# A change to a kernel

A Trainium2 kernel in raw Bass. Each change is traced through the code before it is run; then its result is given, and at the end why.

## The inputs

From the reference program:

~~~python
kernel_name = 'mk_xattn_ffn_d4_seqx_r4_135bb7'
~~~

The reference program's inputs, by name, type and shape:

~~~text
x: float32 [16, 112, 256]
ctx_1024: float32 [16, 375, 256]
mask_BxSxS2_bk1: bool [16, 112, 375]
mask_Bx1xS2_ik0: int32 [16, 1, 375]
L0_xattn_Wk: float32 [256, 256]
L0_xattn_bk: float32 [256]
L0_xattn_Wq: float32 [256, 256]
L0_xattn_bq: float32 [256]
L0_xattn_Wc: float32 [256, 256]
L0_xattn_bc: float32 [256]
L0_ffn_Wr: float32 [256, 8]
L0_ffn_W1: float32 [8, 256, 1024]
L0_ffn_b1: float32 [8, 1024]
L0_ffn_W2: float32 [8, 1024, 256]
L0_ffn_b2: float32 [8, 256]
L1_xattn_Wq: float32 [256, 16, 64]
L1_xattn_Wk: float32 [256, 16, 64]
L1_xattn_Wv: float32 [256, 16, 64]
L1_xattn_Wo: float32 [16, 64, 256]
L1_xattn_proj: float32 [128, 64]
L1_ffn_w1: float32 [8, 256, 128]
L1_ffn_b1: float32 [8, 128]
L1_ffn_w2: float32 [8, 128, 256]
L1_ffn_b2: float32 [8, 256]
L1_ffn_centroids: float32 [8, 256]
L1_ffn_w_route: float32 [8, 256]
L2_xattn_Wq: float32 [256, 1024]
L2_xattn_Wk: float32 [256, 1024]
L2_xattn_Wv: float32 [256, 1024]
L2_xattn_Wo: float32 [1024, 256]
L2_xattn_bo: float32 [256]
L2_ffn_rw1: float32 [256, 256]
L2_ffn_rb1: float32 [256]
L2_ffn_rw2: float32 [256, 8]
L2_ffn_rb2: float32 [8]
L2_ffn_ew1: float32 [8, 256, 512]
L2_ffn_eb1: float32 [8, 512]
L2_ffn_ew2: float32 [8, 512, 256]
L2_ffn_eb2: float32 [8, 256]
L3_xattn_Wq: float32 [256, 256]
L3_xattn_bq: float32 [256]
L3_xattn_Wk: float32 [256, 256]
L3_xattn_bk: float32 [256]
L3_xattn_Wv: float32 [256, 256]
L3_xattn_bv: float32 [256]
L3_xattn_Wo: float32 [256, 256]
L3_xattn_bo: float32 [256]
L3_ffn_Wg: float32 [256, 8]
L3_ffn_bg: float32 [8]
L3_ffn_W1: float32 [8, 256, 256]
L3_ffn_b1: float32 [8, 256]
L3_ffn_W2: float32 [8, 256, 256]
L3_ffn_b2: float32 [8, 256]
~~~

## The kernel

This version passes the check below. Parts that the changes do not touch are left out, as marked.

~~~python
from contextlib import ExitStack
import numpy as np
import concourse.bass as bass
from concourse import mybir
F32 = mybir.dt.float32
F16 = mybir.dt.float16
BF16 = mybir.dt.bfloat16
U32 = mybir.dt.uint32
ALU = mybir.AluOpType
ACT = mybir.ActivationFunctionType
AX = mybir.AxisListType
B, S, D = 16, 112, 256
SK, KT, KP = 375, 3, 125
DC = D // 128
H = 16
E = 8
GT = 4
G = B // GT
GW = GT * S
LN_EPS = 1e-5
HI, LO = 0, 1
PARTS = ((LO, HI), (HI, LO), (HI, HI))
WS = 64.0
# ... lines 24 to 34 left out
    def sb(self, name, shape, dt=F32):
        return self.stack.enter_context(self.nc.sbuf_tensor(f"{self.tag}_{name}", shape, dt))
# ... lines 37 to 40 left out
    def sem(self, name):
        self.sems.append(self.nc.alloc_semaphore(f"{self.tag}_{name}"))
        return self.sems[-1]
def wait_for(eng, sem, value):
    if not isinstance(value, int) or value > 0:
# ... lines 46 to 60 stand in the diff
                pool.wait_ge(blank, 1)
                pool.affine_select(out=ident[:, :], in_=ident[:, :], compare_op=ALU.not_equal, fill=1.0,
                                   base=0, pattern=[[-1, 128]], channel_multiplier=1).then_inc(made, 1)
                pool.iota(iota8[:, :], pattern=[[1, E]], base=0, channel_multiplier=0,
                          allow_small_or_imprecise_dtypes=True).then_inc(made, 1)
def layernorm_phase(nc, tag, X, XT, ident, xn=None, fetch=None, prepare=None, prepare_act=None, kept=None):
    ACT_ROWS = 10
    with ExitStack() as st:
# ... lines 69 to 75 left out
        xn = m.sb("xn", [S, B, D]) if xn is None else xn
# ... lines 77 to 79 left out
        act_rows, dve_rows, turned, evacuated = (m.sem(n) for n in ("act_rows", "dve_rows", "turned", "evac"))
        with nc.Block() as block:
            if fetch is not None:
                @block.sync
                def _(sp):
                    fetch(sp)
            if prepare is not None:
                @block.gpsimd
                def _(pool):
                    prepare(pool)
# ... lines 90 to 93 left out
            def _(dve):
                def statistics(g):
                    for b in range(g * GT, (g + 1) * GT):
                        dve.bn_stats(stats[:, b, :], X[:, b, :]).then_inc(stats_done, 1)
                def aggregate(g):
                    dve.wait_ge(stats_done, (g + 1) * GT)
                    for b in range(g * GT, (g + 1) * GT):
                        dve.bn_aggr(mean_var[:, b, :], stats[:, b, :]).then_inc(mv_done, 1)
                def invert(g):
                    dve.wait_ge(std_done, g + 1)
                    dve.reciprocal(rstd[:, g * GT:(g + 1) * GT], std[:, g * GT:(g + 1) * GT]).then_inc(rstd_done, 1)
                def shifts(g):
                    dve.wait_ge(rstd_done, g + 1)
                    dve.scalar_tensor_tensor(shift[:, g * GT:(g + 1) * GT], mean_var[:, g * GT:(g + 1) * GT, 0], -1.0,
                                             rstd[:, g * GT:(g + 1) * GT], ALU.mult, ALU.mult).then_inc(shift_done, 1)
# ... lines 109 to 134 left out
                def root(g):
                    act.wait_ge(mv_done, (g + 1) * GT)
                    act.activation(std[:, g * GT:(g + 1) * GT], mean_var[:, g * GT:(g + 1) * GT, 1], ACT.Sqrt,
                                   bias=eps[:, 0:1]).then_inc(std_done, 1)
# ... lines 139 to 170 left out
        self.X, self.XT, self.ident, self.xn, self.banks = X, XT, ident, rows, banks
# ... lines 172 to 177 left out
        self.rstd_done, self.shift_done, self.act_rows, self.dve_rows = (
            m.sem(n) for n in ("ln_rstd", "ln_shift", "ln_act_rows", "ln_dve_rows"))
        self.turned, self.act_taken, self.dve_taken = (m.sem(n) for n in ("ln_turned", "ln_act_taken", "ln_dve_taken"))
    def begin(self, dve):
        dve.memset(self.eps[:, :], LN_EPS).then_inc(self.eps_made, 1)
    def statistics(self, dve, g):
        for b in range(g * GT, (g + 1) * GT):
            dve.bn_stats(self.stats[:, b, :], self.X[:, b, :]).then_inc(self.stats_done, 1)
    def aggregate(self, dve, g):
        dve.wait_ge(self.stats_done, (g + 1) * GT)
        for b in range(g * GT, (g + 1) * GT):
            dve.bn_aggr(self.mean_var[:, b, :], self.stats[:, b, :]).then_inc(self.mv_done, 1)
    def invert(self, dve, g):
        dve.wait_ge(self.std_done, g + 1)
        dve.reciprocal(self.rstd[:, g * GT:(g + 1) * GT], self.std[:, g * GT:(g + 1) * GT]).then_inc(self.rstd_done, 1)
    def shifts(self, dve, g):
        dve.wait_ge(self.rstd_done, g + 1)
        dve.scalar_tensor_tensor(self.shift[:, g * GT:(g + 1) * GT], self.mean_var[:, g * GT:(g + 1) * GT, 0], -1.0,
                                 self.rstd[:, g * GT:(g + 1) * GT], ALU.mult, ALU.mult).then_inc(self.shift_done, 1)
    def normalise_dve(self, dve, g):
        dve.wait_ge(self.rstd_done, g + 1)
        for b in range(g * GT, (g + 1) * GT):
            dve.tensor_scalar(self.xn[:, b, :], self.X[:, b, :], self.mean_var[:, b, 0:1], self.rstd[:, b:b + 1],
                              ALU.subtract, ALU.mult).then_inc(self.dve_rows, 1)
    def take_dve(self, dve, g, c, place):
        dve.wait_ge(self.turned, place + 1)
        dve.tensor_copy(self.XT[:, c, g * GW:(g + 1) * GW], self.banks[g][c][:, 0:GW]).then_inc(self.dve_taken, 1)
    def begin_act(self, act):
        act.wait_ge(self.eps_made, 1)
        act.activation(self.warm[:, :], self.eps[:, :], ACT.Sqrt)
    def root(self, act, g):
        act.wait_ge(self.mv_done, (g + 1) * GT)
        act.activation(self.std[:, g * GT:(g + 1) * GT], self.mean_var[:, g * GT:(g + 1) * GT, 1], ACT.Sqrt,
                       bias=self.eps[:, 0:1]).then_inc(self.std_done, 1)
    def normalise_act(self, act, g):
        act.wait_ge(self.shift_done, g + 1)
        for b in range(g * GT, (g + 1) * GT):
            act.activation(self.xn[:, b, :], self.X[:, b, :], ACT.Identity, bias=self.shift[:, b:b + 1],
                           scale=self.rstd[:, b:b + 1]).then_inc(self.act_rows, 1)
    def take_act(self, act, g, c, place):
        act.wait_ge(self.turned, place + 1)
        act.copy(self.XT[:, c, g * GW:(g + 1) * GW], self.banks[g][c][:, 0:GW]).then_inc(self.act_taken, 1)
    def turn(self, pe, g, rows_done, count):
        pe.wait_ge(rows_done, count)
        for c in range(DC):
            for t in range(GT):
                mm = pe.transpose(self.banks[g][c][:, t * S:(t + 1) * S], self.xn[:, g * GT + t, c * 128:(c + 1) * 128],
                                  self.ident[0:S, 0:S])
            mm.then_inc(self.turned, 1)
# ... lines 227 to 230 left out
        self.ctxT, self.given = ctxT, {"k": Wk, "q": Wq, "v": Wv}
        self.v = m.sb("v", [128, 2, KT, inner])
        self.w16 = {w: m.sb(f"w{w}16", [128, 2, DC, inner], F16) for w in ("q", "k", "v")}
# ... lines 234 to 238 left out
        self.w_hi, self.w_split, self.kc_hi, self.kc_split = (m.sem(n) for n in ("w_hi", "w_split", "kc_hi", "kc_split"))
    def load_context(self, sp, b):
        sp.dma_start(self.kc[:, b % 2, :, :], self.ctxT[b].rearrange("(c p) s -> p c s", p=128)).then_inc(self.kc_in[b % 2], 16)
    def fetch(self, sp):
        for w in ("k", "q", "v"):
            sp.dma_start(self.staged[w], chunked(self.given[w])).then_inc(self.w_in[w], 16)
        for b in range(2):
            self.load_context(sp, b)
# ... lines 247 to 257 left out
    def high_context(self, act, b):
        act.wait_ge(self.kc_in[b], 16)
        act.copy(self.kc16[:, b, HI, :, :], self.kc[:, b, :, :]).then_inc(self.kc_hi, 1)
# ... lines 261 to 264 left out
def wide_attention_phase(nc, tag, X, XT, ident, given, Wo, bo, mask):
    HD, NP = 64, H // 2
    C = NP
    INNER = H * HD
    TURN, WEIGH = 2, 3
    NPAIR = B * NP
    FIRST, LAST = -9, NPAIR + WEIGH + 1
# ... lines 272 to 277 left out
        found = []
# ... lines 279 to 293 left out
        found = units_at(s)
# ... lines 295 to 297 left out
    number = {unit: n for n, unit in enumerate(order)}
    keys = {unit: n for n, unit in enumerate(u for u in order if u[0] == "k")}
    values = {unit: n for n, unit in enumerate(u for u in order if u[0] == "v")}
    queries = {unit: n for n, unit in enumerate(u for u in order if u[0] == "q")}
    with ExitStack() as st:
        m = Mem(nc, st, tag)
        v, kc, kc16, kc_in, kc_hi, kc_split = given.v, given.kc, given.kc16, given.kc_in, given.kc_hi, given.kc_split
        wq16, wk16, wv16 = (given.w16[w] for w in ("q", "k", "v"))
        wo16 = m.sb("wo16", [128, 2, C, D], F16)
        bo_bc = m.sb("bo_bc", [S, D])
        k16 = m.sb("k16", [128, 2, C, SK], F16)
        q16 = m.sb("q16", [128, 2, 2, C, GW], F16)
        mask_raw = m.sb("mask_raw", [S, 2, SK], mask.dtype)
# ... lines 311 to 313 left out
        wo = q16[:, 1, :, :, :].rearrange("p z c s -> p (z c s)").bitcast(F32)[:, 0:C * D].rearrange("p (c d) -> p c d", d=D)
        rest_in = m.sem("rest_in")
        mask_in = [m.sem(f"mask_in{i}") for i in range(2)]
        x_hi, x_split = m.sem("x_hi"), m.sem("x_split")
        projected = m.sem("projected")
        emptied = [m.sem(f"emptied{i}") for i in range(2)]
        k_hi, k_done, q_hi, q_done = (m.sem(n) for n in ("k_hi", "k_done", "q_hi", "q_done"))
        mask_made, scored, least_done, exp_done = (m.sem(n) for n in ("mask_made", "scored", "least", "exp_done"))
# ... lines 322 to 339 left out
        norm = Normalised(m, X, XT, ident, space[:, 0:B * D].rearrange("s (b d) -> s b d", d=D),
                          [[s_bank[:, c, :] for c in range(DC)], [t_bank[:, c, :] for c in range(DC)], y_bank,
                           [t_bank[:, c, :] for c in range(DC)]])
        def count(unit):
            return number[unit] // 2 + 1
        with nc.Block() as block:
# ... lines 346 to 367 left out
                def split_context(b):
                    pool.wait_ge(kc_hi, b + 1)
                    pool.tensor_tensor(kc16[:, b % 2, LO, :, :], kc[:, b % 2, :, :], kc16[:, b % 2, HI, :, :],
                                       ALU.subtract).then_inc(kc_split, 1)
# ... lines 372 to 392 left out
                def high_context(b):
                    act.wait_ge(kc_in[b % 2], 16 * (b // 2 + 1))
                    if b >= 2:
                        act.wait_ge(projected, number["v", b - 2, (2, 1)] + 1)
                    act.copy(kc16[:, b % 2, HI, :, :], kc[:, b % 2, :, :]).then_inc(kc_hi, 1)
# ... lines 398 to 505 left out
                def invert(p):
                    dve.wait_ge(exp_done, 2 * p + 2)
                    dve.reciprocal(inv[:, p % 4, :], total[:, p % 4, :]).then_inc(inverted, 1)
# ... lines 509 to 589 left out
            def _(pe):
# ... lines 591 to 642 left out
                def turn(p):
# ... lines 644 to 671 left out
                for s in steps:
# ... lines 673 to 678 left out
                    if s == -2:
                        pe.wait_ge(norm.act_taken, 4)
# ... lines 681 to 683 left out
                    if 0 <= s - TURN < NPAIR:
                        turn(s - TURN)
                    for unit in units_at(s):
# ... lines 687 to 693 stand in the diff
    VW = 2 * HD
    CONST_M, CONST_MASK = 32768.0, 65504.0
    KS = 48 + (2 if mask is not None else 0)
    KM = KS + 2
    SLOTS = ((HI, HI), (LO, HI), (HI, LO))
# ... lines 699 to 712 stand in the diff
            found += [("turn_n", b, 0)] if t == TURN_N else []
            found += [("out", b, 0)] if t == OUT else []
        return [u for u in found if u[0] == "v"] + [u for u in found if u[0] != "v"]
    order = [unit for s in range(FIRST, LAST + 1) for unit in units_at(s)]
    number = {unit: n for n, unit in enumerate(order)}
# ... lines 718 to 722 left out
    earlier = {use: shared[n - 3] for n, use in enumerate(shared) if n >= 3}
    with ExitStack() as st:
        m = Mem(nc, st, tag)
        wq = m.sb("wq", [128, DC, D])
        wk = m.sb("wk", [128, DC, D])
        wo = m.sb("wo", [128, DC, D])
        bqT = m.sb("bqT", [128, 2])
        bkT = m.sb("bkT", [128, 2])
        bo_bc = m.sb("bo_bc", [S, D])
        kc = m.sb("kc", [128, 3, DC, SK])
        kc16 = m.sb("kc16", [128, 4, 2, DC, SK], F16)
        wk16 = m.sb("wk16", [128, 2, DC, D], F16)
        const = m.sb("const", [2, GW], F16)
        k = m.sb("k", [128, 4, NP, SK], F16)
        q = m.sb("q", [128, 2, NP, GW], F16)
        values = m.sb("values", [KP, 2, KT, H, VW])
        ident16 = m.sb("ident16", [S, S], F16)
        if Wv is not None:
            wv = m.sb("wv", [128, DC, D])
            wv16 = m.sb("wv16", [128, 2, DC, D], F16)
            bvT = m.sb("bvT", [128, DC])
        else:
            v_in_sb = m.sb("v_in_sb", [KP, 2, KT, D])
        if mask is not None:
# ... lines 747 to 753 stand in the diff
        k_in = [m.sem(f"k_in{i}") for i in range(4)]
# ... lines 755 to 757 left out
        mask_in, mask_made = m.sem("mask_in"), m.sem("mask_made")
        projected, emptied = m.sem("projected"), m.sem("emptied")
        high_made, low_made, v_made = m.sem("high_made"), m.sem("low_made"), m.sem("v_made")
# ... lines 761 to 804 stand in the diff
        mx = m.sb("mx", [S, 2, H])
        m16 = m.sb("m16", [S, 2, 2, 2, NP], F16)
# ... lines 807 to 811 left out
        yT = m.sb("yT", [128, DC, S])
# ... lines 813 to 818 stand in the diff
                def stack_keys(b):
                    u = b % 4
                    sp.wait_ge(low_made, raw_number["k", b, 1] + 1)
                    if b >= 4:
                        sp.wait_ge(shifted, NP * (b - 3))
                    for r in range(2):
# ... lines 825 to 827 left out
                        if mask is not None:
                            if b == 0 and r == 0:
                                sp.wait_ge(mask_made, 1)
                            sp.dma_start(k[64 * r + 48:64 * r + 50, u, :, :],
                                         mask_row[b:2 * B:B, :].unsqueeze(1).to_broadcast([2, NP, SK])).then_inc(k_in[u], 16)
                def stack_queries(g, r):
                    sp.wait_ge(low_made, raw_number["q", g, r] + 1)
                    if g >= 2:
                        sp.wait_ge(shifted, NP * GT * (g - 1))
                    for i, (part, _) in enumerate(SLOTS):
                        sp.dma_start(q[64 * r + 16 * i:64 * r + 16 * i + 16, g % 2, :, :],
                                     q_parts[:, part, r, :]).then_inc(q_in[g % 2], 16)
                def stack_maxima(b):
                    g, t = divmod(b, GT)
                    sp.wait_ge(emptied, number["m", b, 0] + 1)
# ... lines 843 to 854 stand in the diff
                            load_values(sp, b)
# ... lines 856 to 861 left out
            def _(pool):
                def split(unit):
# ... lines 864 to 873 left out
                    pool.wait_ge(emptied, number[unit] + 1)
# ... lines 875 to 877 left out
                def split_context(b):
# ... lines 879 to 894 stand in the diff
                            if b >= 2:
                                pool.wait_ge(weighed, 4 * (b - 1))
# ... lines 897 to 904 stand in the diff
                def exponentiate(p):
# ... lines 906 to 908 left out
                    act.activation(PT[:, p % 4, :, :], pair_bank[slot["turned", p]][0:KP, :, 0:KT * S],
                                   ACT.Exp).then_inc(exp_done, 1)
                def high_context(b):
                    act.wait_ge(kc_in[b % 3], 16 * (b // 3 + 1))
                    if b >= 4:
                        act.wait_ge(projected, number[("v", b - 4, 2) if Wv is not None else ("k", b - 4, 1)] + 1)
                    act.copy(kc16[:, b % 4, HI, :, :], kc[:, b % 3, :, :]).then_inc(kc_hi, 1)
                def take_y(b):
                    act.wait_ge(weighed, 4 * b + 4)
                    if b >= 1:
                        act.wait_ge(projected, number["turn_y", b - 1, 0] + 1)
                    act.copy(y_sb[:, :, :], y_bank[:, 0:4 * S].rearrange("p (n s) -> p n s", s=S)).then_inc(y_out, 1)
                def evacuate(unit):
                    kind, b, c = unit
                    act.wait_ge(projected, number[unit] + 1)
                    if kind in "kq":
                        n = raw_number[unit]
# ... lines 926 to 931 stand in the diff
                        if b >= 2:
                            act.wait_ge(weighed, 4 * (b - 1))
                        act.mul(values[:, b % 2, c, :, 0:HD], p_bank[0:KP, 0:D].rearrange("p (h d) -> p h d", d=HD),
                                1.0 / WS).then_inc(emptied, 1)
                    elif kind == "m":
                        if b >= 2:
                            act.wait_ge(m_in[b % 2], 32 * (b // 2))
# ... lines 939 to 953 stand in the diff
                    if 0 <= p < NPAIR:
# ... lines 955 to 961 left out
            def _(dve):
# ... lines 963 to 967 left out
                def split_maxima(b):
                    most = mx[:, b % 2, :].rearrange("s (n r) -> s r n", r=2)
                    dve.wait_ge(max_done, NP * (b + 1))
                    dve.tensor_scalar(m16[:, b % 2, :, 0, :], most, -1.0 / CONST_M, None, ALU.mult).then_inc(split_hi, 1)
# ... lines 972 to 974 left out
                def normalise(b):
                    n = number["turn_y", b, 0]
                    heads = p_bank[0:S, :].rearrange("s (h d) -> s h d", d=VW)
                    dve.wait_ge(projected, n + 1)
                    dve.reciprocal(inv[:, :], heads[:, :, HD]).then_inc(inverted, 1)
                    dve.wait_ge(inverted, b + 1)
                    dve.tensor_tensor(yn[:, b % 2, :].rearrange("s (h d) -> s h d", d=HD), heads[:, :, 0:HD],
                                      inv[:, :].unsqueeze(2).to_broadcast([S, H, HD]), ALU.mult).then_inc(emptied, 1)
                def add_out(b):
# ... lines 984 to 998 stand in the diff
                        if s == 8 * b + 7:
                            split_maxima(b)
                    for kind, b, _ in units_at(s):
                        if kind == "w":
                            dve.wait_ge(projected, 1)
                            dve.tensor_tensor(bo_bc[:, :], p_bank[0:S, 0:D], bo_bc[:, :], ALU.add).then_inc(emptied, 1)
                        if kind == "turn_y":
                            normalise(b)
                        if kind == "out":
                            add_out(b)
                dve.wait_ge(emptied, len(order))
            @block.tensor
            def _(pe):
                def claim(use):
# ... lines 1013 to 1015 left out
                    return pair_bank[slot[use]]
                def score(p):
                    bank = claim(("score", p))
                    b, pair = divmod(p, NP)
# ... lines 1020 to 1025 stand in the diff
                            pe.wait_ge(q_in[g % 2], 16 * 2 * len(SLOTS) * (g // 2 + 1))
                    for r in range(2):
                        mm = pe.matmul(bank[0:S, r, 0:SK], q[64 * r:64 * r + KS, g % 2, pair, t * S:(t + 1) * S],
                                       k[64 * r:64 * r + KS, b % 4, pair, :], start=True, stop=True)
# ... lines 1030 to 1042 left out
                def weigh(n):
# ... lines 1044 to 1047 left out
                    if blk == 0:
                        if ctx is not None:
                            pe.wait_ge(v_made, b + 1)
                        else:
                            pe.wait_ge(emptied, number["v", b, 2] + 1)
# ... lines 1053 to 1061 left out
                def project(unit):
                    kind, b, c = unit
                    n = number[unit]
# ... lines 1065 to 1070 stand in the diff
                    elif kind == "k":
                        pe.wait_ge(w_split, 1)
                        pe.wait_ge(kc_split, b + 1)
                        for n, (x, z) in enumerate(PARTS):
                            for i in range(DC):
# ... lines 1076 to 1081 stand in the diff
                    elif kind == "v":
                        pe.wait_ge(w_split, 2)
                        for n, (x, z) in enumerate(PARTS):
                            for i in range(DC):
                                mm = pe.matmul(p_bank[0:KP, 0:D], kc16[:, b % 4, x, i, c * KP:(c + 1) * KP], wv16[:, z, i, :],
                                               start=n == i == 0, stop=(n, i) == (2, DC - 1))
                    elif kind == "m":
                        pe.wait_ge(split_done, b + 1)
                        if b == 0:
                            pe.wait_ge(ident_made, 1)
                        mm = pe.matmul(p_bank[0:32, 0:S], m16[:, b % 2, :, :, :].rearrange("s r i n -> s (r i n)"), ident16[:, :],
                                       start=True, stop=True)
                    elif kind == "turn_y":
                        pe.wait_ge(y_out, b + 1)
                        for blk in range(4):
                            mm = pe.transpose(p_bank[0:S, blk * 128:(blk + 1) * 128], y_sb[:, blk, :], ident[:, :])
                    elif kind == "turn_n":
# ... lines 1099 to 1109 stand in the diff
                    if 0 <= p < NPAIR:
                        score_turned(p)
# ... lines 1112 to 1115 left out
def linear_attention_phase(nc, tag, X, XT, ident, ctxT, Wq, Wk, projT, Wv, Wo):
    DH, M, EPS = 64, 128, 1e-3
    RATIO = 1.0 / float(np.sqrt(M))
    C = H // 2
    INNER = H * DH
# ... lines 1121 to 1125 left out
    LAST = SLOTS * (B - 1) + 36
    FEATURES_AT = {5: (0, 0), 7: (0, 1), 9: (0, 2), 10: (1, 0), 12: (1, 1), 14: (1, 2)}
    VALUES_AT = {8: (0, 0), 9: (1, 0), 11: (2, 0), 12: (0, 1), 13: (1, 1), 15: (2, 1)}
    def units_at(s):
        found = []
# ... lines 1131 to 1148 left out
    place, position, holder, before = {}, 0, {}, {}
# ... lines 1150 to 1158 left out
    with ExitStack() as st:
        m = Mem(nc, st, tag)
        wq16 = m.sb("wq16", [128, 2, DC, INNER], F16)
        wk16 = m.sb("wk16", [128, 2, DC, INNER], F16)
        wv16 = m.sb("wv16", [128, 2, DC, INNER], F16)
        wo = m.sb("wo", [128, C, D])
# ... lines 1165 to 1171 left out
        wk_in, w_in, rest_in = m.sem("wk_in"), m.sem("w_in"), m.sem("rest_in")
        wk_hi, wk_split, w_hi, w_split = (m.sem(n) for n in ("wk_hi", "wk_split", "w_hi", "w_split"))
# ... lines 1174 to 1176 left out
        projected = {kind: m.sem(f"{kind}_made") for kind in ("k", "features", "v", "q", "qf")}
        k_hi, k_done, q_hi, q_done, v_hi, v_done = (m.sem(n) for n in ("k_hi", "k_done", "q_hi", "q_done", "v_hi", "v_done"))
        f_evac, f_hi, f_low, qp_done, ones_made = (m.sem(n) for n in ("f_evac", "f_hi", "f_low", "qp_done", "ones"))
# ... lines 1180 to 1195 left out
        def load_context(sp, b):
            sp.dma_start(kc[:, b % 2, :, :], ctxT[b].rearrange("(c p) s -> p c s", p=128)).then_inc(kc_in[b % 2], 16)
# ... lines 1198 to 1228 left out
            def _(sp):
                for b in range(2, B):
                    sp.wait_ge(kc_split, b - 1)
                    load_context(sp, b)
            @block.gpsimd
            def _(pool):
                def split_context(b):
                    pool.wait_ge(kc_hi, b + 1)
                    pool.tensor_tensor(kc16[:, b % 2, LO, :, :], kc[:, b % 2, :, :], kc16[:, b % 2, HI, :, :],
                                       ALU.subtract).then_inc(kc_split, 1)
# ... lines 1239 to 1269 left out
                def high_context(b):
                    act.wait_ge(kc_in[b % 2], 16 * (b // 2 + 1))
                    if b >= 2:
                        act.wait_ge(projected["v"], vals["v", b - 2, (2, 1)] + 1)
                    act.copy(kc16[:, b % 2, HI, :, :], kc[:, b % 2, :, :]).then_inc(kc_hi, 1)
# ... lines 1275 to 1572 left out
def dense_ffn_phase(nc, tag, X, XT, gates, ident, W1, W2, b1, b2, Wr, cent, following):
    F = 128
# ... lines 1575 to 1593 left out
        def fetch(sp):
            sp.dma_start(cn[:, :], cent).then_inc(small_in, 16)
            sp.dma_start(wr[:, :, E:LW], chunked(Wr)).then_inc(small_in, 16)
            sp.dma_start(b2s[:, :], b2).then_inc(small_in, 16)
            sp.dma_start(w1[:, :, :, :], W1.rearrange("e (c p) f -> p e c f", p=128)).then_inc(w_in, 16)
            sp.dma_start(w2[:, :, :], W2.rearrange("e p f -> p e f")).then_inc(w_in, 16)
            sp.dma_start(b1s[:, :, :], b1).then_inc(w_in, 16)
# ... lines 1601 to 1604 left out
        both = m.sb("both", [S, B, LW])
# ... lines 1606 to 1633 left out
            def _(sp):
                following.fetch(sp)
# ... lines 1636 to 1829 left out
        self.kind = kind
# ... lines 1831 to 1836 left out
        self.before = m.sb("before", [S, S], F16)
        self.ones = m.sb("ones", [S, S], F16)
        self.edges = m.sb("edges", [S, B * S // 128])
        self.index = m.sb("index", [S, self.tiles])
# ... lines 1841 to 1844 left out
        self.blank, self.made = m.sem("blank"), m.sem("made")
# ... lines 1846 to 1924 left out
    def fetch(self, sp):
        sp.dma_start(self.bias[:, :], self.b12).then_inc(self.bias_in, 16)
        for n in range(self.RING):
            self.load(sp, n)
# ... lines 1929 to 1953 left out
def route_phase(nc, tag, X, XT, ident, iota8, r, w, xnd, biasd, Wr, xn, x2, bias=None, rw1=None, rb1=None):
    kind = r.kind
# ... lines 1956 to 1961 left out
        weights_in, logits_done, link, hid, hid_evac, xn_stored = (
            m.sem(n) for n in ("weights_in", "logits_done", "link", "hid", "hid_evac", "xn_stored"))
# ... lines 1964 to 2003 left out
            def _(pool):
                for i, g in enumerate((1, 3)):
                    low_parts(pool, g).then_inc(x2_low[1], 1)
                r.constants(pool)
# ... lines 2008 to 2080 left out
def experts_phase(nc, tag, X, XT, ident, r, w, xnd, ytd, func, xn=None, out=None):
    K, NT, F, FC = r.K, r.tiles, w.F, w.FC
# ... lines 2083 to 2115 left out
        ident16, ones16, warm = m.sb("ident16", [128, 128], F16), m.sb("ones16", [128, 128], F16), m.sb("warm", [128, 1])
# ... lines 2117 to 2488 left out
def build(nc, a, out, stop=8):
    with ExitStack() as st:
        m = Mem(nc, st, "all")
        X = m.sb("X", [S, B, D])
        XT = m.sb("XT", [128, DC, B * S])
        gates = m.sb("gates", [S, E, B])
        ident = m.sb("ident", [128, 128])
        iota8 = m.sb("iota8", [128, E])
# ... lines 2497 to 2503 stand in the diff
                w = Weights(nc, Mem(nc, st2, f"w{t}"), W1, W2, b12, F)
                with ExitStack() as st3:
                    xn = w.rows_space() if F == 1024 else Mem(nc, st2 if add_xn else st3, f"x{t}").sb("xn", [S, B, D])
                    x2 = w.parts_space() if F == 1024 else Mem(nc, st3, f"y{t}").sb("x2", [S, B, 2, D], F16)
                    route_phase(nc, f"q{t}", X, XT, ident, iota8, r, w, xnd, biasd, Wr, xn, x2, bias=bias, rw1=rw1, rb1=rb1)
# ... lines 2509 to 2515 stand in the diff
        def sub2():
            linear_attention_phase(nc, "a2", X, XT, ident, a["ctxT"], a["L1_Wq"], a["L1_Wk"], a["L1_projT"],
# ... lines 2518 to 2526 left out
        def sub6():
            narrow_attention_phase(nc, "a6", X, XT, ident, a["ctxT"], a["L3_Wq"], a["L3_Wk"], a["L3_xattn_Wo"],
                                   a["L3_xattn_bo"], a["L3_bq"], a["L3_bk"], Wv=a["L3_xattn_Wv"], bv=a["L3_bv"],
                                   mask=a["mask_Bx1xS2_ik0"])
# ... lines 2531 to 2578 left out
~~~

## The check

Each version is built for the chip and then run in the instruction-level simulator with its race detector on. The run must end, and the outputs must be finite and agree with the reference within bounds. A version can fail by a data race, a semaphore race, a deadlock, NaN or inf, wrong values, a read of memory that it has not written, or a refusal by the build. The simulator fills memory that was never written with NaN and refuses most reads of bytes that still belong to an earlier tile.

## Change 1, to the kernel above

~~~diff
--- before.py
+++ after.py
@@ -46,15 +46,11 @@
         eng.wait_ge(sem, value)
 def chunked(w):
     return w.rearrange("(c p) m -> p c m", p=128)
-def load_phase(nc, x, X, ident, iota8):
+def load_phase(nc, ident, iota8):
     with ExitStack() as st:
         m = Mem(nc, st, "load")
-        x_in, blank, made = m.sem("x_in"), m.sem("blank"), m.sem("made")
+        blank, made = m.sem("blank"), m.sem("made")
         with nc.Block() as block:
-            @block.sync
-            def _(sp):
-                sp.dma_start(X[:, :, :], x.rearrange("b s d -> s b d")).then_inc(x_in, 16)
-                sp.wait_ge(x_in, 16)
             @block.gpsimd
             def _(pool):
                 pool.memset(ident[:, :], 0.0).then_inc(blank, 1)
@@ -687,7 +683,7 @@
                         project(unit)
                     if 0 <= s - WEIGH < NPAIR:
                         weigh(s - WEIGH)
-def narrow_attention_phase(nc, tag, X, XT, ident, ctxT, Wq, Wk, Wo, bo, bq, bk, ctx=None, Wv=None, bv=None, mask=None):
+def narrow_attention_phase(nc, tag, X, XT, ident, ctxT, Wq, Wk, Wo, bo, bq, bk, ctx=None, Wv=None, bv=None, mask=None, x=None):
     HD, NP = 16, H // 2
     LAG = 13
     NPAIR = B * NP
@@ -699,14 +695,16 @@
     N_STACK = 2 * len(SLOTS) + (2 if mask is not None else 0)
     N_CONST = 2 * (2 if mask is not None else 1)
     FIRST, LAST = -29, 8 * (B - 1) + LAG + 13
+    RAMP = [("k", 0, 0), ("k", 0, 1), ("k", 1, 0), ("k", 1, 1), ("q", 0, 0), ("q", 0, 1)]
     K_AT, Q_AT, V_AT, M_AT = (-16, -12), (-29, -21), (5, 6, 11), 9
     TURN_Y, TURN_N, OUT = LAG + 9, LAG + 10, LAG + 13
     def units_at(s):
-        found = [("w", 0, 0)] if s == FIRST and bv is not None else []
+        found = [("w", 0, 0)] if s == FIRST + 8 and bv is not None else []
+        found += [RAMP[s - FIRST]] if s - FIRST < len(RAMP) else []
         for b in range(B):
             t = s - 8 * b
-            found += [("k", b, K_AT.index(t))] if t in K_AT else []
-            found += [("q", b // GT, Q_AT.index(t))] if t in Q_AT and b % GT == 0 else []
+            found += [("k", b, K_AT.index(t))] if t in K_AT and b >= 2 else []
+            found += [("q", b // GT, Q_AT.index(t))] if t in Q_AT and b % GT == 0 and b > 0 else []
             found += [("v", b, V_AT.index(t))] if t in V_AT and Wv is not None else []
             found += [("m", b, 0)] if t == M_AT else []
             found += [("turn_y", b, 0)] if t == TURN_Y else []
@@ -747,7 +745,9 @@
             mask_raw = m.sb("mask_raw", [2 * B, SK], mask.dtype)
             mask_row = m.sb("mask_row", [2 * B, SK], F16)
             mask_const = m.sb("mask_const", [2, GW], F16)
-        weights_in, ident_made, bias_scaled = (m.sem(n) for n in ("weights_in", "ident_made", "bias_scaled"))
+        wk_in, wq_in, rest_in, ident_made, bias_scaled = (
+            m.sem(n) for n in ("wk_in", "wq_in", "rest_in", "ident_made", "bias_scaled"))
+        x_in = [m.sem(f"x_in{g}") for g in range(G)]
         const_made, const_in, ones_made = (m.sem(n) for n in ("const_made", "const_in", "ones_made"))
         w_hi, w_split, kc_hi, kc_split = (m.sem(n) for n in ("w_hi", "w_split", "kc_hi", "kc_split"))
         kc_in = [m.sem(f"kc_in{i}") for i in range(3)]
@@ -761,44 +761,11 @@
         scored, max_done, split_hi, split_done = (m.sem(n) for n in ("scored", "max_done", "split_hi", "split_done"))
         shifted, exp_done, weighed, y_out = (m.sem(n) for n in ("shifted", "exp_done", "weighed", "y_out"))
         inverted, biased = m.sem("inverted"), m.sem("biased")
-        n_weights = 6 + (2 if Wv is not None else 0)
+        N_REST = 2 + (2 if Wv is not None else 0)
         def load_context(sp, b):
             sp.dma_start(kc[:, b % 3, :, :], ctxT[b].rearrange("(c p) s -> p c s", p=128)).then_inc(kc_in[b % 3], 16)
         def load_values(sp, b):
             sp.dma_start(v_in_sb[:, b % 2, :, :], ctx[b].rearrange("(j p) d -> p j d", p=KP)).then_inc(v_in[b % 2], 16)
-        def fetch(sp):
-            sp.dma_start(wk[:, :, :], chunked(Wk)).then_inc(weights_in, 16)
-            sp.dma_start(bkT[:, :], bk).then_inc(weights_in, 16)
-            sp.dma_start(wq[:, :, :], chunked(Wq)).then_inc(weights_in, 16)
-            sp.dma_start(bqT[:, :], bq).then_inc(weights_in, 16)
-            sp.dma_start(wo[:, :, :], chunked(Wo)).then_inc(weights_in, 16)
-            sp.dma_start(bo_bc[:, :], bo.unsqueeze(0).to_broadcast([S, D])).then_inc(weights_in, 16)
-            if Wv is not None:
-                sp.dma_start(wv[:, :, :], chunked(Wv)).then_inc(weights_in, 16)
-                sp.dma_start(bvT[:, :], bv).then_inc(weights_in, 16)
-            if mask is not None:
-                for i in range(2):
-                    sp.dma_start(mask_raw[i * B:(i + 1) * B, :], mask.rearrange("b o s -> b (o s)")).then_inc(mask_in, 16)
-            for b in range(3):
-                load_context(sp, b)
-            if ctx is not None:
-                for b in range(2):
-                    load_values(sp, b)
-            for r in range(2):
-                sp.wait_ge(const_made, 1)
-                sp.dma_start(k[64 * r + KS:64 * r + KM, :, :, :].rearrange("p u n s -> p (u n) s"),
-                             const[:, 0:SK].unsqueeze(1).to_broadcast([2, 4 * NP, SK])).then_inc(const_in, 16)
-            if mask is not None:
-                for r in range(2):
-                    sp.wait_ge(const_made, 2)
-                    sp.dma_start(q[64 * r + 48:64 * r + 50, :, :, :].rearrange("p u n s -> p (u n) s"),
-                                 mask_const[:, :].unsqueeze(1).to_broadcast([2, 2 * NP, GW])).then_inc(const_in, 16)
-        def prepare(pool):
-            pool.memset(const[:, :], CONST_M).then_inc(const_made, 1)
-            if mask is not None:
-                pool.memset(mask_const[:, :], CONST_MASK).then_inc(const_made, 1)
-            pool.memset(values[:, :, :, :, HD:VW], 1.0).then_inc(ones_made, 1)
-        layernorm_phase(nc, tag + "n", X, XT, ident, fetch=fetch, prepare=prepare)
         raw = m.sb("raw", [128, 2, GW])
         k_parts = m.sb("k_parts", [128, 2, 2, 2, SK], F16)
         q_parts = m.sb("q_parts", [128, 2, 2, GW], F16)
@@ -813,6 +780,8 @@
         two_banks = lambda name: m.stack.enter_context(nc.psum_tensor(f"{tag}_{name}", [128, 2, 512], F32))
         pair_bank = [two_banks(f"pair{i}") for i in range(3)]
         y_bank, p_bank = m.bank("y"), m.bank("p")
+        norm = Normalised(m, X, XT, ident, m.sb("xn", [S, B, D]),
+                          [[pair_bank[g % 3][:, c, :] for c in range(DC)] for g in range(G)])
         with nc.Block() as block:
             @block.sync
             def _(sp):
@@ -843,12 +812,54 @@
                     for r in range(2):
                         sp.dma_start(q[64 * r + KS:64 * r + KM, g % 2, :, t * S:(t + 1) * S],
                                      mT[16 * r:16 * r + 16, b % 2, :]).then_inc(m_in[b % 2], 16)
+                def load_x(g):
+                    if x is not None:
+                        sp.dma_start(X[:, g * GT:(g + 1) * GT, :],
+                                     x.rearrange("b s d -> s b d")[:, g * GT:(g + 1) * GT, :]).then_inc(x_in[g], 16)
+                load_x(0)
+                sp.dma_start(wk[:, :, :], chunked(Wk)).then_inc(wk_in, 16)
+                sp.dma_start(bkT[:, :], bk).then_inc(wk_in, 16)
+                load_context(sp, 0)
+                for g in range(1, G):
+                    load_x(g)
+                load_context(sp, 1)
+                sp.dma_start(wq[:, :, :], chunked(Wq)).then_inc(wq_in, 16)
+                sp.dma_start(bqT[:, :], bq).then_inc(wq_in, 16)
+                if mask is not None:
+                    for i in range(2):
+                        sp.dma_start(mask_raw[i * B:(i + 1) * B, :], mask.rearrange("b o s -> b (o s)")).then_inc(mask_in, 16)
+                for r in range(2):
+                    sp.wait_ge(const_made, 1)
+                    sp.dma_start(k[64 * r + KS:64 * r + KM, :, :, :].rearrange("p u n s -> p (u n) s"),
+                                 const[:, 0:SK].unsqueeze(1).to_broadcast([2, 4 * NP, SK])).then_inc(const_in, 16)
+                if mask is not None:
+                    for r in range(2):
+                        sp.wait_ge(const_made, 2)
+                        sp.dma_start(q[64 * r + 48:64 * r + 50, :, :, :].rearrange("p u n s -> p (u n) s"),
+                                     mask_const[:, :].unsqueeze(1).to_broadcast([2, 2 * NP, GW])).then_inc(const_in, 16)
                 for s in steps:
+                    if s == FIRST + 2:
+                        stack_keys(0)
+                    if s == FIRST + 4:
+                        stack_keys(1)
+                    if s == FIRST + 6:
+                        stack_queries(0, 0)
+                        stack_queries(0, 1)
+                    if s == FIRST + 8:
+                        sp.dma_start(wo[:, :, :], chunked(Wo)).then_inc(rest_in, 16)
+                        sp.dma_start(bo_bc[:, :], bo.unsqueeze(0).to_broadcast([S, D])).then_inc(rest_in, 16)
+                        if Wv is not None:
+                            sp.dma_start(wv[:, :, :], chunked(Wv)).then_inc(rest_in, 16)
+                            sp.dma_start(bvT[:, :], bv).then_inc(rest_in, 16)
+                        load_context(sp, 2)
+                        if ctx is not None:
+                            for b in range(2):
+                                load_values(sp, b)
                     for b in range(B):
                         t = s - 8 * b
-                        if t == -11:
+                        if t == -11 and b >= 2:
                             stack_keys(b)
-                        if t in (-22, -14) and b % GT == 0:
+                        if t in (-22, -14) and b % GT == 0 and b > 0:
                             stack_queries(b // GT, (t + 22) // 8)
                         if t == -6 and ctx is not None and b >= 2:
                             sp.wait_ge(v_made, b - 1)
@@ -879,16 +890,23 @@
                     pool.wait_ge(kc_hi, b + 1)
                     pool.tensor_tensor(kc16[:, b % 4, LO, :, :], kc[:, b % 3, :, :], kc16[:, b % 4, HI, :, :],
                                        ALU.subtract).then_inc(kc_split, 1)
+                pool.memset(const[:, :], CONST_M).then_inc(const_made, 1)
+                if mask is not None:
+                    pool.memset(mask_const[:, :], CONST_MASK).then_inc(const_made, 1)
+                pool.memset(values[:, :, :, :, HD:VW], 1.0).then_inc(ones_made, 1)
                 split_context(0)
-                pool.wait_ge(weights_in, 16 * n_weights)
-                pool.tensor_scalar(bqT[:, :], bqT[:, :], float(HD) ** -0.5, None, ALU.mult).then_inc(bias_scaled, 1)
                 for s in steps:
+                    if s == FIRST + 1:
+                        split_context(1)
+                    if s == FIRST + 3:
+                        pool.wait_ge(wq_in, 32)
+                        pool.tensor_scalar(bqT[:, :], bqT[:, :], float(HD) ** -0.5, None, ALU.mult).then_inc(bias_scaled, 1)
                     for unit in units_at(s):
                         if unit[0] in "kq":
                             split(unit)
                     for b in range(B):
                         t = s - 8 * b
-                        if t == -19 and b >= 1:
+                        if t == -19 and b >= 2:
                             split_context(b)
                         if t == 8 and ctx is not None:
                             pool.wait_ge(v_in[b % 2], 16 * (b // 2 + 1))
@@ -897,8 +915,10 @@
                             pool.tensor_copy(values[:, b % 2, :, :, 0:HD],
                                              v_in_sb[:, b % 2, :, :].rearrange("p j (h d) -> p j h d", d=HD)).then_inc(v_made, 1)
                         if t == 16:
+                            if b == 0:
+                                pool.wait_ge(rest_in, 16 * N_REST)
                             if bv is not None and b == 0:
-                                pool.wait_ge(emptied, 1)
+                                pool.wait_ge(emptied, number["w", 0, 0] + 1)
                             pool.tensor_tensor(X[:, b, :], X[:, b, :], bo_bc[:, :], ALU.add).then_inc(biased, 1)
             @block.scalar
             def _(act):
@@ -926,6 +946,8 @@
                         width, bias, by = (SK, bkT, 1.0 / WS) if kind == "k" else (GW, bqT, float(HD) ** -0.5)
                         if n >= 2:
                             act.wait_ge(low_made, n - 1)
+                        if kind == "q":
+                            act.wait_ge(bias_scaled, 1)
                         act.activation(raw[:, n % 2, 0:width], p_bank[:, 0:width], ACT.Identity,
                                        bias=bias[:, c:c + 1], scale=by).then_inc(emptied, 1)
                     elif kind == "v":
@@ -939,15 +961,36 @@
                         act.copy(mT[:, b % 2, :], p_bank[0:32, 0:S]).then_inc(emptied, 1)
                     else:
                         act.copy(yT[:, :, :], p_bank[:, 0:DC * S].rearrange("p (c s) -> p c s", s=S)).then_inc(emptied, 1)
+                norm.begin_act(act)
+                act.wait_ge(wk_in, 32)
+                act.mul(wk16[:, HI, :, :], wk[:, :, :], WS).then_inc(w_hi, 1)
                 high_context(0)
-                act.wait_ge(weights_in, 16 * n_weights)
-                act.mul(wk16[:, HI, :, :], wk[:, :, :], WS).then_inc(w_hi, 1)
-                if Wv is not None:
-                    act.mul(wv16[:, HI, :, :], wv[:, :, :], WS).then_inc(w_hi, 1)
-                act.wait_ge(bias_scaled, 1)
-                act.wait_ge(ones_made, 1)
                 for s in steps:
-                    for b in range(1, B):
+                    if s == FIRST:
+                        norm.root(act, 0)
+                    if s == FIRST + 1:
+                        high_context(1)
+                        norm.root(act, 1)
+                        norm.normalise_act(act, 0)
+                    if s == FIRST + 2:
+                        norm.root(act, 2)
+                        norm.normalise_act(act, 1)
+                        norm.take_act(act, 0, 0, 0)
+                        norm.take_act(act, 0, 1, 1)
+                        norm.root(act, 3)
+                    if s == FIRST + 5:
+                        norm.take_act(act, 1, 0, 2)
+                        norm.take_act(act, 1, 1, 3)
+                    if s == FIRST + 6:
+                        norm.take_act(act, 2, 0, 4)
+                    if s == FIRST + 7:
+                        norm.take_act(act, 3, 0, 6)
+                    if s == FIRST + 10 and Wv is not None:
+                        act.wait_ge(rest_in, 16 * N_REST)
+                        act.mul(wv16[:, HI, :, :], wv[:, :, :], WS).then_inc(w_hi, 1)
+                    if s == FIRST + 11:
+                        act.wait_ge(ones_made, 1)
+                    for b in range(2, B):
                         if s == 8 * b - 20:
                             high_context(b)
                     p = s - LAG
@@ -984,15 +1027,41 @@
                     dve.wait_ge(projected, number["out", b, 0] + 1)
                     dve.wait_ge(biased, b + 1)
                     dve.tensor_tensor(X[:, b, :], p_bank[0:S, 0:D], X[:, b, :], ALU.add).then_inc(emptied, 1)
-                for i, w, w16 in ((0, wk, wk16),) + (((1, wv, wv16),) if Wv is not None else ()):
+                def low_weight(i, w, w16):
                     dve.wait_ge(w_hi, i + 1)
                     dve.scalar_tensor_tensor(w16[:, LO, :, :], w[:, :, :], WS, w16[:, HI, :, :], ALU.mult,
                                              ALU.subtract).then_inc(w_split, 1)
-                dve.tensor_copy(ident16[:, :], ident[0:S, 0:S]).then_inc(ident_made, 1)
-                if mask is not None:
-                    dve.wait_ge(mask_in, 32)
-                    dve.tensor_scalar(mask_row[:, :], mask_raw[:, :], 0, -CONST_MASK, ALU.is_equal, ALU.mult).then_inc(mask_made, 1)
+                def statistics(g):
+                    if x is not None:
+                        dve.wait_ge(x_in[g], 16)
+                    norm.statistics(dve, g)
+                norm.begin(dve)
+                statistics(0)
+                norm.aggregate(dve, 0)
+                low_weight(0, wk, wk16)
                 for s in steps:
+                    if FIRST + 1 <= s <= FIRST + 3:
+                        g = s - FIRST
+                        statistics(g)
+                        norm.invert(dve, g - 1)
+                        norm.aggregate(dve, g)
+                        norm.shifts(dve, g - 1)
+                    if s == FIRST + 2 and mask is not None:
+                        dve.wait_ge(mask_in, 32)
+                        dve.tensor_scalar(mask_row[:, :], mask_raw[:, :], 0, -CONST_MASK, ALU.is_equal,
+                                          ALU.mult).then_inc(mask_made, 1)
+                    if s == FIRST + 4:
+                        norm.normalise_dve(dve, 2)
+                    if s == FIRST + 5:
+                        norm.invert(dve, 3)
+                        norm.normalise_dve(dve, 3)
+                    if s == FIRST + 6:
+                        norm.take_dve(dve, 2, 1, 5)
+                    if s == FIRST + 7:
+                        norm.take_dve(dve, 3, 1, 7)
+                        dve.tensor_copy(ident16[:, :], ident[0:S, 0:S]).then_inc(ident_made, 1)
+                    if s == FIRST + 10 and Wv is not None:
+                        low_weight(1, wv, wv16)
                     if 0 <= s < NPAIR:
                         maximum(s)
                     for b in range(B):
@@ -1020,6 +1089,8 @@
                     g, t = divmod(b, GT)
                     if p == 0:
                         pe.wait_ge(const_in, 16 * N_CONST)
+                        pe.wait_ge(norm.act_taken, 6)
+                        pe.wait_ge(norm.dve_taken, 2)
                     if pair == 0:
                         pe.wait_ge(k_in[b % 4], 16 * N_STACK * (b // 4 + 1))
                         if t == 0:
@@ -1065,6 +1136,7 @@
                     if n >= 1:
                         pe.wait_ge(emptied, n)
                     if kind == "w":
+                        pe.wait_ge(rest_in, 16 * N_REST)
                         for i in range(DC):
                             mm = pe.matmul(p_bank[0:S, 0:D], bvT[:, i:i + 1].to_broadcast([128, S]), wo[:, i, :],
                                            start=i == 0, stop=i == DC - 1)
@@ -1076,6 +1148,10 @@
                                 mm = pe.matmul(p_bank[:, 0:SK], wk16[:, z, i, c * 128:(c + 1) * 128], kc16[:, b % 4, x, i, :],
                                                start=n == i == 0, stop=(n, i) == (2, DC - 1))
                     elif kind == "q":
+                        pe.wait_ge(wq_in, 32)
+                        pe.wait_ge(norm.act_taken, 2 if b == 0 else 6)
+                        if b > 0:
+                            pe.wait_ge(norm.dve_taken, 2)
                         for i in range(DC):
                             mm = pe.matmul(p_bank[:, 0:GW], wq[:, i, c * 128:(c + 1) * 128], XT[:, i, b * GW:(b + 1) * GW],
                                            start=i == 0, stop=i == DC - 1)
@@ -1099,11 +1175,19 @@
                         for i in range(DC):
                             mm = pe.transpose(p_bank[:, i * S:(i + 1) * S], yn[:, b % 2, i * 128:(i + 1) * 128], ident[0:S, 0:S])
                     else:
+                        pe.wait_ge(rest_in, 16 * N_REST)
                         for i in range(DC):
                             mm = pe.matmul(p_bank[0:S, 0:D], yT[:, i, :], wo[:, i, :], start=i == 0, stop=i == DC - 1)
                     mm.then_inc(projected, 1)
-                pe.wait_ge(weights_in, 16 * n_weights)
                 for s in steps:
+                    if s == FIRST + 2:
+                        norm.turn(pe, 0, norm.act_rows, GT)
+                    if s == FIRST + 4:
+                        norm.turn(pe, 1, norm.act_rows, 2 * GT)
+                    if s == FIRST + 6:
+                        norm.turn(pe, 2, norm.dve_rows, GT)
+                        pe.wait_ge(norm.act_taken, 2)
+                        norm.turn(pe, 3, norm.dve_rows, 2 * GT)
                     p = s - LAG
                     if 0 <= s < NPAIR:
                         score(s)
@@ -2497,7 +2581,7 @@
         xnd = nc.dram_tensor("rows", (B * S, 2 * D), F16, kind="Internal").ap()
         biasd = nc.dram_tensor("bias_parts", (2, E * (512 + D)), F16, kind="Internal").ap()
         ytd = nc.dram_tensor("expert_rows", (2 * B * S + 1 + 128 * (2 * B * S // 128 + E - 1), D), F32, kind="Internal").ap()
-        load_phase(nc, a["x"], X, ident, iota8)
+        load_phase(nc, ident, iota8)
         def sparse_ffn(t, kind, W1, W2, b12, F, func, Wr, bias=None, add_xn=False, rw1=None, rb1=None, out=None):
             with ExitStack() as st2:
                 r = Route(Mem(nc, st2, f"r{t}"), kind)
@@ -2509,7 +2593,7 @@
                 experts_phase(nc, f"f{t}", X, XT, ident, r, w, xnd, ytd, func, xn=xn if add_xn else None, out=out)
         def sub0():
             narrow_attention_phase(nc, "a0", X, XT, ident, a["ctxT"], a["L0_WqT"], a["L0_WkT"], a["L0_WcT"],
-                                   a["L0_xattn_bc"], a["L0_bq"], a["L0_bk"], ctx=a["ctx_1024"])
+                                   a["L0_xattn_bc"], a["L0_bq"], a["L0_bk"], ctx=a["ctx_1024"], x=a["x"])
         def sub1():
             sparse_ffn(1, "prob", a["L0_ffn_W1"], a["L0_ffn_W2"], a["L0_b12"], 1024, ACT.Gelu,
                        a["L0_ffn_Wr"])
~~~

### Trace

1. Hunks in order.
 - `load_phase` loses its X load and `x_in`.
 - `narrow_attention_phase` gains `x`. `RAMP` puts k/q units of b=0,1 and g=0 at steps FIRST..FIRST+5, and unit `w` moves to FIRST+8.
 - `weights_in` becomes `wk_in`, `wq_in` and `rest_in`, and `x_in[g]` is added.
 - `fetch`, `prepare` and the `layernorm_phase` call go. `Normalised` is added on `pair_bank[g % 3]`, with `xn` in SBUF.
 - SP: loads move into the block, with early stacks and rest loads at FIRST+8.
 - Pool: memsets, `split_context(1)`, `bqT` scaling, and waits on `rest_in` and on `emptied` for `w`.
 - ACT: `bias_scaled` wait for q, roots, normalisations, takes, late `wv16`.
 - DVE: statistics, inverses, shifts, rows of g=2,3, takes, mask, `ident16`, late low weight.
 - PE: waits in `score`, `w`, `q` and `out`, and turns at FIRST+2, +4 and +6.
 - `build` passes `x=a["x"]` to sub0 only.

2. X in sub0. Who writes X before DVE reads it? `load_x(g)` increments `x_in[g]` by 16, and `statistics(g)` waits on 16 of that own semaphore. ACT reads X in `normalise_act` after `shift_done`, which follows `rstd_done`, `std_done`, `mv_done` and `stats_done`. The `mv_done` chain covers ACT, so this closes.

3. Statistics chain, FIRST = -29. Before the loop DVE aggregates g=0 (`mv_done` 4). ACT at -29 runs root(0), `std_done` 1. DVE at -28: statistics(1), invert(0), aggregate(1), shifts(0). ACT at -28: root(1) needs `mv_done` 8, then normalise 0 needs `shift_done` 1. ACT at -27: root(2) needs 12, normalise 1 needs `shift_done` 2, both takes of g=0, then root(3) needs 16. Can root(3) block what it waits for? DVE at -26 needs only `std_done` 3 for invert(2) before aggregate(3), and root(2) already gave it. No cycle.

4. Turns. PE at -27 needs `act_rows` 4, given by ACT at -28. The takes of g=0 want `turned` 1 and 2. At -25 turn 1 needs `act_rows` 8, given at -27. At -23 turn 2 needs `dve_rows` 4 (DVE at -25), and turn 3 needs `act_taken` 2 before reusing `pair_bank[0]`, and `dve_rows` 8 (DVE at -24). Takes at places 4, 5, 6, 7 want `turned` 5..8. ACT and DVE take c=0 and c=1, which are different banks. `act_taken` totals 2+2+1+1 = 6 and `dve_taken` 2, matching the waits in `score` at p=0. Bank reuse closes there.

5. Ramp. Project (k,0,0) needs `w_split` 1 and `kc_split` 1, both produced before the loops. (k,1,0) at -27 needs `kc_split` 2: ACT `high_context(1)` at -28 feeds Pool `split_context(1)` at -28. (q,0,0) at -25 needs `wq_in` 32 and `act_taken` 2. Its evacuation needs `bias_scaled` 1 from Pool at -26. SP stacks keys 0 at -27 after `low_made` 2, and `mask_made` 1 comes from DVE in the same step with no need of SP beyond `mask_in`. Parts of `split` are left out. The printed waits show no cycle.

6. Space. The new persistent `xn` is 16·256·4 = 16384 bytes. The large printed tiles are `k` 24000, `q` 14336, `values` 12288, `kc16` 12000 and `kc` 9000. Some declarations are left out, so no exact total forms, and the printed ones leave wide room below 208 KiB. PSUM: three pairs plus `y` and `p` give 8 banks, and `Normalised` is handed existing banks.

7. Unit `w`, present in sub6, which passes `bv`. It was first in `order` with number 0. Now six RAMP units precede it, so `number["w", 0, 0]` = 6. Pool's wait was changed from `emptied` 1 to `number["w", 0, 0] + 1` = 7. Was the DVE consumer changed as well? It stands outside every hunk: `dve.wait_ge(projected, 1)` and then `dve.tensor_tensor(bo_bc[:, :], p_bank[0:S, 0:D], bo_bc[:, :], ALU.add).then_inc(emptied, 1)`. `projected` reaches 1 at the (k,0,0) projection, at -29. The result of `w` is `projected` 7. The wait no longer covers its producer.

8. Does something else on DVE hold it back? Before step -21 DVE ran `take_dve(3, 1, 7)`, which needs `turned` 8. PE gives that at -23, before `project(w)` at -21. `ident16` copying waits for nothing further. `low_weight(1, ...)` is at -19, after. The mask wait was earlier. So the DVE add may start right after step -22, while PE still has `emptied` 6 and `rest_in` 64 to wait for before its `w` matmul writes `p_bank[0:S, 0:D]`. The DVE read and PE write of that bank are unordered. The Trainium skill's PSUM page says TensorE and VectorE on one bank and quadrant at once collide and must be guarded by semaphore.

9. `bo_bc` as well. SP starts its load at -21 under `rest_in`, after both query stacks have waited `low_made` up to 6. DVE never waits on `rest_in`. Formerly `projected` 1 implied it, since PE waited all of `weights_in` first. Now DVE reads and rewrites `bo_bc` with nothing ordering it against the DMA write. The add probably runs before the bytes land, so it reads stale or unwritten bytes, and the DMA then overwrites the sum.

10. Side effect: DVE's early `emptied` increment is not ordered with ACT's sixth, from (q,0,1). PE's wait for 6 before `w` could be met by five ACT increments plus this one. That is a semaphore race as well, reached through the same stale constant, but ACT's evacuation at -24 usually lands earlier.

11. Other moved loads. `wo` is read by `w` and `out`, each after PE's `rest_in`. `wv` is read by ACT after `rest_in`, then by DVE after `w_hi` 2. `bkT` is covered by ACT's `wk_in` 32. These close.

12. Sub0 has no `bv`, so it gets past the ramp on the printed waits. Sub6 meets the fault on every schedule: the DVE add is unordered against both the `bo_bc` DMA and the `w` matmul. A data race ranks first; the `emptied` semaphore race ranks behind it, and so do an unwritten or stale read and wrong values, since these last depend on timing or on what the bytes held. The forecast is a data race in sub6.

Verdict before the run: it fails with a data race (chance of passing: 4 in 100).

### Result

The version failed with a data race.

~~~text
PsumBankConflict: PSUM bank conflict (core 0): DVE READ(a6_p) and the earlier Activation READ(a6_p) both use PSUM bank 7, partitions 0-31, and nothing orders them: the earlier instruction is Activation instruction #2328 and engine DVE is only synchronized with Activation instructions through #2325.
Prior Instruction I-44344 : ACT Activation wait:S[a6_bias_scaled]>=1 out=[dt.float32@a6_raw_set+448:[[896, 128], [1, 448]]] in=[dt.float32@a6_p_set:[[512, 128], [1, 448]], dt.float32@a6_bqT_set+1:[[2, 128], [1, 1]], 0.25, 0] func=ActivationFunctionType.Identity  update:S[a6_emptied]++1
Current Instruction I-45216 : DVE TensorTensor wait:S[a6_projected]>=1 out=[dt.float32@a6_bo_bc_set:[[256, 112], [1, 256]]] in=[dt.float32@a6_p_set:[[512, 112], [1, 256]], dt.float32@a6_bo_bc_set:[[256, 112], [1, 256]]] op=AluOpType.add  update:S[a6_emptied]++1
~~~

## Trying a fix

Steps 7, 8 and 10 found this: DVE's I-45216 passes on `a6_projected` >= 1, the count of (k,0,0), not of `w`, which now has number 6. It meets Activation's I-44344, the read of PSUM bank 7 for `a6_raw`. The wait must derive its count from `number`.

~~~diff
--- before.py
+++ after.py
@@ -1070,5 +1070,5 @@
                     for kind, b, _ in units_at(s):
                         if kind == "w":
-                            dve.wait_ge(projected, 1)
+                            dve.wait_ge(projected, number["w", 0, 0] + 1)
                             dve.tensor_tensor(bo_bc[:, :], p_bank[0:S, 0:D], bo_bc[:, :], ALU.add).then_inc(emptied, 1)
                         if kind == "turn_y":
~~~

At `projected` 7 the `w` matmul is complete, and PE has by then waited for `emptied` 6 and `rest_in` 64. That orders the DVE add after the ACT evacuations, the `bo_bc` load and the matmul, and its own `emptied` increment becomes the seventh. PE, SP and Pool need nothing later from DVE to reach `w`, so no cycle appears. The remaining risk is a later fault in sub6 that this one hid, perhaps in left-out lines; a pass is likely. Chance of passing: 88 in 100.

The patched version passed the check.

The pass confirms that counting the wait from `number` removes the reported conflict and that no later fault in sub6 was hidden behind it; the patched version was not run on a chip. The patch cures the fault: DVE now waits for the `w` matmul whose result it adds, order that the data needs. The ramp and the split loads all stay, and no printed line shows another place to mend.

## Why change 1 failed

The deciding rule is from the Trainium skill's PSUM page: two engines on one bank and quadrant need ordering, reads against reads included. Before the change `w` was the first unit, so nothing had used `p_bank` before it in this phase, and PE had waited for all of `weights_in`.

A chip would be exposed too: overlapping reads raise `PSUM_COLLISION` and mostly return wrong data, and by the code the add can also take the wrong `p_bank` contents or an unloaded `bo_bc` (not run).

The trace in hindsight. The forecast of a data race in sub6 was right. Step 7 decided it by finding the unchanged `projected` 1 against a needed 7. Step 8 named the DVE read against the PE write. The reported partner is ACT's read for ("q", 0, 1), whose missing order step 10 stated, as a semaphore matter. The `bo_bc` fault of step 9 and the `emptied` race of step 10 were not reported; by the code the patched version has neither, since `projected` 7 implies `rest_in` 64 and `emptied` 6. Step 5 leaned on left-out parts of `split`, and step 6's "wide room" on declarations left out; the patched version, which built and passed, shows that neither a cycle nor a lack of space arose, but not how much room is left. Step 6's list of large printed tiles also leaves out `X` (16384 bytes) and `XT` (14336). Step 10's "usually lands earlier" was a guess.

To carry over. When a change moves a unit later in a numbered order, look for every literal semaphore target that encoded its old place, on each consumer engine, including lines outside the diff; then list the other buffers, such as `bo_bc`, that the old wait also covered.
